# A change to a kernel

A Trainium2 kernel in raw Bass. Each change is traced through the code before it is run; then its result is given, and at the end why.

## The inputs

From the reference program:

~~~python
kernel_name = 'mk_adj_preln_d1_adj_r2_0f634a'
_drawn_inputs = setup_inputs
def setup_inputs(seed: int=0):
    np.random.seed(seed)
    _w = jnp.asarray
    def _rec_inputs():
        import jax
        import jax.numpy as jnp
        _gk = jax.random.key(seed)
        x = -0.0005207 + 1.001 * jax.random.normal(jax.random.fold_in(_gk, 1), (4096, 128), jnp.float32)
        _w = (1.0 + jnp.arange(4096, dtype=jnp.float32)) ** (-0.5)
        _w = _w / _w.mean()
        _pij = jnp.clip(0.000488281 * _w[:, None] * _w[None, :], 0.0, 1.0)
        _a = jax.random.uniform(jax.random.fold_in(_gk, 2), (4096, 4096)) < _pij
        adj = _a.astype(jnp.int32)
        return (x, adj)
    x, adj = _rec_inputs()
    def _L0_gnn_setup():
        import jax, jax.numpy as jnp
        import numpy as np
        MIN_NORM = 1e-15
        EPS = 1e-07
        MASK_FILL = -9000000000000000.0
        def logmap0(x, c):
            K = 1.0 / c
            sqrtK = K ** 0.5
            y = x[:, 1:]
            y_norm = jnp.clip(jnp.linalg.norm(y, axis=-1, keepdims=True), MIN_NORM)
            theta = jnp.clip(x[:, :1] / sqrtK, 1.0 + EPS)
            res = sqrtK * jnp.arccosh(theta) * y / y_norm
            return jnp.concatenate([jnp.zeros_like(x[:, :1]), res], axis=1)
        def proj(x, c):
            K = 1.0 / c
            y = x[:, 1:]
            x0 = jnp.sqrt(K + jnp.sum(y * y, axis=-1, keepdims=True))
            return jnp.concatenate([x0, y], axis=1)
        def expmap0(u, c):
            K = 1.0 / c
            sqrtK = K ** 0.5
            x = u[:, 1:]
            x_norm = jnp.clip(jnp.linalg.norm(x, axis=-1, keepdims=True), MIN_NORM)
            theta = x_norm / sqrtK
            res = jnp.concatenate([sqrtK * jnp.cosh(theta), sqrtK * jnp.sinh(theta) * x / x_norm], axis=1)
            return proj(res, c)
        key = jax.random.key(seed)
        k1, k2, k3, k4, k5 = jax.random.split(key, 5)
        N, D_in, D_out = (4096, 128, 128)
        x = jax.random.normal(k1, (N, D_in), dtype=jnp.float32)
        adj = jax.random.randint(k2, (N, N), 0, 2, dtype=jnp.int32)
        W_gcn = jax.random.normal(k3, (D_in - 1, D_out - 1), dtype=jnp.float32)
        std_w = 1.414 * (2.0 / (D_out + D_out)) ** 0.5
        W_att = jax.random.normal(k4, (D_out, D_out), dtype=jnp.float32) * std_w
        std_a = 1.414 * (2.0 / (2 * D_out + 1)) ** 0.5
        a_att = jax.random.normal(k5, (2 * D_out, 1), dtype=jnp.float32) * std_a
        return {'x': x, 'adj': adj, 'k': 1, 'W_gcn': W_gcn, 'W_att': W_att, 'a_att': a_att}
    _L0_gnn_all = _L0_gnn_setup()
    _L0_gnn_in = {k: v for k, v in _L0_gnn_all.items() if k in ('W_gcn', 'W_att', 'a_att')}
    del _L0_gnn_all
    return {'x': x, 'adj': adj, 'L0_gnn_W_gcn': _L0_gnn_in['W_gcn'], 'L0_gnn_W_att': _L0_gnn_in['W_att'], 'L0_gnn_a_att': _L0_gnn_in['a_att']}
def setup_inputs(seed=0):
    import zlib
    import numpy as np
    out = dict(_drawn_inputs(seed))
    spreads = {}
    factors = {}
    for name, (base, spread) in spreads.items():
        noise = np.random.default_rng([zlib.crc32(name.encode()), seed]).standard_normal(out[name].shape)
        drawn = base * np.exp(spread * noise) if base else spread * noise
        out[name] = jnp.asarray(drawn.astype(out[name].dtype))
    for name, factor in factors.items():
        out[name] = (out[name] * factor).astype(out[name].dtype)
    return out
~~~

## The kernel

This version passes the check below. Parts that the changes do not touch are left out, as marked.

~~~python
import concourse.bass as bass
from concourse import mybir
from contextlib import ExitStack
P = 128
N = 4096
F = 128
TILES = N // P
SLOT = 4096
SLOTS = 8
RING = 4
WIDE, NARROW = 8, 4
WIDES, NARROWS = 3, 2
GROUPS = WIDES + NARROWS
CHUNKS = TILES * N // SLOT
BANK = 512
BT = BANK // F
QUARTERS = 4
QT = TILES // QUARTERS
EPS = 2.0 ** -23
ROOT_EPS = (EPS * (EPS + 2.0)) ** 0.5
G_SCALE = 512.0
class Chain:
    def __init__(self, eng, sem):
        self.eng, self.sem, self.base, self.n = eng, sem, 0, 0
    def __call__(self, ins):
        self.n += 1
        ins.then_inc(self.sem, 1)
        self.eng.wait_ge(self.sem, self.base + self.n)
    def enter(self, it, per):
        self.before, self.per = self.n, per
        self.base, self.n = it * per + self.before, 0
    def leave(self, trips):
        assert self.n == self.per, self.n
        self.base, self.n = 0, self.before + trips * self.per
def layer(nc, x, adj, wg, wgT, wa, waT, a, out):
    f32, i32, bf16, f16 = mybir.dt.float32, mybir.dt.int32, mybir.dt.bfloat16, mybir.dt.float16
    ALU, ACT, AX = mybir.AluOpType, mybir.ActivationFunctionType, mybir.AxisListType
    ctx = ExitStack()
    with ctx:
        def sb(name, shape, dt=f32):
            return ctx.enter_context(nc.sbuf_tensor("sb_" + name, shape, dt))
        def sem(name):
            return ctx.enter_context(nc.semaphore(name))
        raw = sb("raw", [P, SLOTS, SLOT], i32)
        mask = sb("mask", [P, RING, SLOT], bf16)
# ... lines 46 to 83 stand in the diff
        zr = sb("zr", [1, WIDE * P], bf16)
        rden = col("rden", WIDE)
        s1, s2, erw, ey = col("s1", WIDE), col("s2", WIDE), col("erw", 2 * WIDE), col("ey", 2 * WIDE)
        eth, etm, ez, ew, elw, ef = (col(n, WIDE) for n in ("eth", "etm", "ez", "ew", "elw", "ef"))
        exn, eep, een, esh, ech = (col(n, WIDE) for n in ("exn", "eep", "een", "esh", "ech"))
        bank = [ctx.enter_context(nc.psum_tensor(f"bank{b}", [P, 512], f32)) for b in range(8)]
        acc = bank[0:2]
        E = [bank[b][:, :].rearrange("p (t f) -> p t f", f=F) for b in (2, 3)]
        junk = [bank[b][:, :].rearrange("p (t f) -> p t f", f=F) for b in (4, 5)]
# ... lines 93 to 116 stand in the diff
        erw_ready, ey_ready, ez_ready = sem("erw_ready"), sem("ey_ready"), sem("ez_ready")
        elw_ready, ef_ready, eexp_ready, o_ready = sem("elw_ready"), sem("ef_ready"), sem("eexp_ready"), sem("o_ready")
        o_stored = sem("o_stored")
        dve_step, act_step = sem("dve_step"), sem("act_step")
        def quarter(k):
            return slice(k * QT, (k + 1) * QT)
        block = ctx.enter_context(nc.Block())
        @block.sync
        def _(sp):
            for k in range(QUARTERS):
                sp.dma_start(xs[:, quarter(k), :], x[:, quarter(k), :]).then_inc(x_in[k], 16)
                if k == 0:
                    sp.wait_ge(v_copied, 1)
                    sp.dma_start(wge[1:P, 1:F], wg).then_inc(w_in, 16)
            def load(n, s):
                sp.dma_start(raw[:, s, :], adj[n]).then_inc(adj_in[s], 16)
            def store(grp, t0, nt):
                sp.wait_ge(o_ready, grp + 1)
# ... lines 135 to 142 stand in the diff
                load(SLOTS + s, s)
            with sp.Fori(1, WIDES) as g:
                for s in range(SLOTS):
                    sp.wait_ge(masks_ready, g * SLOTS + s + 1)
                    load(g * SLOTS + SLOTS + s, s)
                store(g - 1, (g - 1) * WIDE, WIDE)
            store(WIDES - 1, (WIDES - 1) * WIDE, WIDE)
            for n in range(NARROWS):
                store(WIDES + n, WIDES * WIDE + n * NARROW, NARROW)
# ... lines 152 to 165 stand in the diff
                for b in range(2):
                    r = slice(k * QT + b * BT, k * QT + (b + 1) * BT)
# ... lines 168 to 208 stand in the diff
            act.activation(lw2[:, :], w2[:, :], ACT.Ln).then_inc(ln_done, 1)
            act.wait_ge(d_ready, 1)
            act.activation(pp[:, :], dd[:, :], ACT.Exp, bias=negD[:, :]).then_inc(p_ready, 1)
# ... lines 212 to 218 stand in the diff
                    cols = slice(n * BANK, (n + 1) * BANK)
                    act.activation(numT[:, cols], acc[b][:, :], ACT.Copy)
                    last = act.activation(zr[:, cols], acc[b][0:1, :], ACT.Relu, bias=1.0, scale=-1e34)
                last.then_inc(num_ready, 1)
                act.wait_ge(mn_ready, grp + 1)
                act.activation(mn[:, 0:nt, :], mn[:, 0:nt, :], ACT.Exp).then_inc(ex_ready, 1)
                act.wait_ge(em_ready, grp + 1)
                for t in range(nt):
                    last = act.activation(junk[t // BT][:, t % BT, 1:F], hp[:, t, 1:F], ACT.Square,
                                          accum_out=s1[:, t:t + 1])
                last.then_inc(s1_ready, 1)
                act.wait_ge(erw_ready, grp + 1)
                act.activation(ey[:, 0:2 * nt], erw[:, 0:2 * nt], ACT.Sqrt)
                act.activation(eth[:, 0:nt], erw[:, 0:nt], ACT.Sqrt, bias=1.0).then_inc(ey_ready, 1)
                act.wait_ge(ez_ready, grp + 1)
                act.activation(elw[:, 0:nt], ez[:, 0:nt], ACT.Ln, bias=1.0).then_inc(elw_ready, 1)
                act.wait_ge(ef_ready, grp + 1)
                for t in range(nt):
                    last = act.activation(hp[:, t, 1:F], hp[:, t, 1:F], ACT.Sigmoid, scale=ef[:, t:t + 1])
                step(last)
                for t in range(nt):
                    last = act.activation(junk[t // BT][:, t % BT, 1:F], hp[:, t, 1:F], ACT.Square,
                                          accum_out=s2[:, t:t + 1])
                step(last)
                step(act.activation(exn[:, 0:nt], s2[:, 0:nt], ACT.Sqrt))
                act.activation(eep[:, 0:nt], exn[:, 0:nt], ACT.Exp)
                act.activation(een[:, 0:nt], exn[:, 0:nt], ACT.Exp, scale=-1.0).then_inc(eexp_ready, 1)
            with act.Fori(0, WIDES) as g:
                step.enter(g, 3)
                finish(g, WIDE, (0, 1), (g + 1) * SLOTS)
                step.leave(WIDES)
            for n in range(NARROWS):
                finish(WIDES + n, NARROW, (n,), CHUNKS - (NARROWS - 1 - n) * (CHUNKS - WIDES * SLOTS) // NARROWS)
# ... lines 252 to 314 stand in the diff
            dve.sem_inc(root_arg, 1)
            step(dve.tensor_scalar(t1[:, :], n2[:, :], 1.0 / 42.0, 1.0, ALU.mult, ALU.add))
# ... lines 317 to 323 stand in the diff
            dve.wait_ge(exps_done, 1)
            step(dve.tensor_tensor(t2[:, :], ep[:, :], en[:, :], ALU.subtract))
            step(dve.tensor_scalar(t2[:, :], t2[:, :], 0.5, None, ALU.mult))
            step(dve.scalar_tensor_tensor(t2[:, :], n2[:, :], 0.25, t2[:, :], ALU.is_ge, ALU.mult))
            step(dve.tensor_tensor(sh[:, :], t1[:, :], t2[:, :], ALU.add))
            step(dve.tensor_scalar(sh[:, :], sh[:, :], ROOT_EPS, None, ALU.max))
# ... lines 330 to 336 stand in the diff
            step(dve.tensor_tensor(z[:, :], sh[:, :], t2[:, :], ALU.add))
            step(dve.tensor_scalar(t1[:, :], z[:, :], 1.0, None, ALU.add))
            dve.tensor_scalar(w[:, :], t1[:, :], 2.0 ** 60, None, ALU.min)
            step(dve.tensor_scalar(w2[:, :], t1[:, :], 2.0 ** -60, 1.0, ALU.mult, ALU.max))
            dve.sem_inc(ln_arg, 1)
            log1p_factor(z[:, :], t2[:, :])
            step(dve.tensor_tensor(t2[:, :], t2[:, :], coef[:, :], ALU.mult))
            dve.wait_ge(ln_done, 2)
# ... lines 345 to 360 stand in the diff
            dve.wait_ge(p_ready, 1)
            step(dve.tensor_scalar(pw2[:, :].bitcast(i32), pp[:, :].bitcast(i32), 0x7F800000, None,
                                   ALU.bitwise_and))
            step(dve.tensor_scalar(qq[:, :].bitcast(i32), pp[:, :].bitcast(i32), 0x007FFFFF, 0x3F800000,
# ... lines 365 to 389 stand in the diff
                w = nt * P
                for n in range(tiles):
                    cols = slice(n * w, (n + 1) * w)
                    j = chunk * tiles + n
                    last = dve.tensor_scalar(mask[:, s % RING, cols], raw[:, s, cols], 0.0, pw2[:, j:j + 1],
                                             ALU.is_gt, ALU.mult)
                last.then_inc(masks_ready, 1)
            def divide(grp, nt):
                dve.wait_ge(e_ready, grp + 1)
                for n in range(nt // BT):
                    last = dve.reciprocal(rden[:, n * BT:(n + 1) * BT], E[n][:, :, 0])
                step(last)
                dve.wait_ge(o_stored, grp * 16 + 16)
                for n in range(nt // BT):
                    r = slice(n * BT, (n + 1) * BT)
                    last = dve.tensor_tensor(hp[:, r, :], E[n], rden[:, r].unsqueeze(2).to_broadcast([P, BT, F]),
                                             ALU.mult)
                step(last)
                dve.tensor_scalar(mn[:, 0:nt, :], hp[:, 0:nt, :], 0.0, None, ALU.min).then_inc(mn_ready, 1)
            def elu(grp, nt):
                dve.wait_ge(ex_ready, grp + 1)
                dve.scalar_tensor_tensor(hp[:, 0:nt, :], mn[:, 0:nt, :], -1.0, hp[:, 0:nt, :], ALU.add,
                                         ALU.max).then_inc(em_ready, 1)
            def root_args(grp, nt):
                dve.wait_ge(s1_ready, grp + 1)
                step(dve.tensor_scalar(erw[:, 0:nt], s1[:, 0:nt], ROOT_EPS ** 2, None, ALU.max))
                dve.tensor_scalar(erw[:, nt:2 * nt], s1[:, 0:nt], 1e-30, None, ALU.max).then_inc(erw_ready, 1)
            def log_arg(grp, nt):
                dve.wait_ge(ey_ready, grp + 1)
                step(dve.tensor_scalar(etm[:, 0:nt], eth[:, 0:nt], 1.0, None, ALU.add))
                step(dve.reciprocal(etm[:, 0:nt], etm[:, 0:nt]))
                step(dve.tensor_tensor(etm[:, 0:nt], erw[:, 0:nt], etm[:, 0:nt], ALU.mult))
                dve.tensor_tensor(ez[:, 0:nt], ey[:, 0:nt], etm[:, 0:nt], ALU.add).then_inc(ez_ready, 1)
            def log_scale(grp, nt):
                dve.wait_ge(ez_ready, grp + 1)
                log1p_factor(ez[:, 0:nt], ew[:, 0:nt])
                step(dve.reciprocal(etm[:, 0:nt], ey[:, nt:2 * nt]))
                step(dve.tensor_tensor(ew[:, 0:nt], ew[:, 0:nt], etm[:, 0:nt], ALU.mult))
                dve.wait_ge(elw_ready, grp + 1)
                dve.tensor_tensor(ef[:, 0:nt], ew[:, 0:nt], elw[:, 0:nt], ALU.mult).then_inc(ef_ready, 1)
            def output(grp, nt, t0):
                dve.wait_ge(eexp_ready, grp + 1)
                step(dve.tensor_scalar(exn[:, 0:nt], exn[:, 0:nt], 1e-15, None, ALU.max))
                dve.reciprocal(exn[:, 0:nt], exn[:, 0:nt])
                dve.tensor_tensor(ech[:, 0:nt], eep[:, 0:nt], een[:, 0:nt], ALU.add)
                step(dve.tensor_tensor(esh[:, 0:nt], eep[:, 0:nt], een[:, 0:nt], ALU.subtract))
                step(dve.scalar_tensor_tensor(esh[:, 0:nt], esh[:, 0:nt], 0.5, exn[:, 0:nt], ALU.mult, ALU.mult))
                for t in range(nt):
                    dve.scalar_tensor_tensor(hp[:, t, 1:F], hp[:, t, 1:F], esh[:, t:t + 1],
# ... lines 439 to 462 stand in the diff
                g = WIDES + n
                nt, t0 = (WIDE, (WIDES - 1) * WIDE) if n == 0 else (NARROW, (g - 1 - WIDES) * NARROW + WIDES * WIDE)
                for c in range(chunks):
                    masks(WIDES, n * chunks + c, c, NARROW, SLOT // (NARROW * P))
                    if c == 0:
                        divide(g - 1, nt)
                        elu(g - 1, nt)
                    elif c == 1:
                        root_args(g - 1, nt)
                        log_arg(g - 1, nt)
                        log_scale(g - 1, nt)
                    elif c == 2:
                        output(g - 1, nt, t0)
            g = GROUPS - 1
            divide(g, NARROW)
            elu(g, NARROW)
            root_args(g, NARROW)
            log_arg(g, NARROW)
            log_scale(g, NARROW)
            output(g, NARROW, TILES - NARROW)
        @block.tensor
# ... lines 484 to 531 stand in the diff
                        for i, b in enumerate(banks):
                            at = n * nt * P + i * BANK
                            last = pe.matmul(acc[b][:, :], g[:, j, :], mask[:, s % RING, at:at + BANK],
                                             start=(j == 0 and part == 0), stop=(j == TILES - 1 and part == 1))
                last.then_inc(masks_used, 1)
            def attend(grp, nt):
                pe.wait_ge(num_ready, grp + 1)
                for t in range(nt):
                    e = E[t // BT][:, t % BT, :]
                    rows = slice(t * P, (t + 1) * P)
                    pe.matmul(e, numT[:, rows], wae[:, :], start=True, stop=False)
# ... lines 543 to 556 stand in the diff
                for c in range(chunks):
                    gather(WIDES, n * chunks + c, c, NARROW, SLOT // (NARROW * P), (n,))
            attend(GROUPS - 1, NARROW)
STEPS = 14
def kernel(**inputs):
    import numpy as np
    import concourse.bacc as bacc
    from concourse.bass_utils import run_bass_kernel_spmd
    f = np.ascontiguousarray
    adj = np.asarray(inputs["adj"]).reshape(P, TILES, P, TILES)
    chunks, done = [], 0
    for nt in [WIDE] * WIDES + [NARROW] * NARROWS:
        tiles = SLOT // (nt * P)
        group = adj[:, done:done + nt].reshape(P, nt, P, TILES // tiles, tiles)
        chunks.append(group.transpose(3, 2, 4, 1, 0).reshape(-1, P, SLOT))
# ... lines 572 to 574 left out
    arrays = {
        "x": f(inputs["x"]).reshape(P, TILES, F),
        "adj": f(adj),
        "wg": f(wg), "wgT": f(wg.T), "wa": f(wa), "waT": f(wa.T),
        "a": f(np.asarray(inputs["L0_gnn_a_att"]).reshape(2, F).T),
# ... lines 580 to 583 left out
    out = nc.dram_tensor("out", (P, TILES * F), mybir.dt.float32, kind="ExternalOutput").ap()
    layer(nc, *args, out)
    r = run_bass_kernel_spmd(nc, [arrays], core_ids=[0])
    return r.results[0]["out"].reshape(N, F)
~~~

## The check

Each version is built for the chip and then run in the instruction-level simulator with its race detector on. The run must end, and the outputs must be finite and agree with the reference within bounds. A version can fail by a data race, a semaphore race, a deadlock, NaN or inf, wrong values, a read of memory that it has not written, or a refusal by the build. The simulator fills memory that was never written with NaN and refuses most reads of bytes that still belong to an earlier tile. The race detector takes semaphore waits and drains, with what follows from them, as order. Queue order serves between TensorE's matmuls and transposes, except in the row-tile case below; on another engine it does not order a compute instruction's write after an earlier compute instruction's read, whatever the distance. It also counts as data races, when nothing orders them, two engines on one PSUM bank and 32-partition quadrant, reads included; two matmuls from different row tiles of one tiling mode into one bank and quadrant; and two Pool instructions in which different Q7 cores both read or both write the same 16 partitions, the cores being counted from each operand's start partition. A wait on an engine's compute instruction covers its earlier compute instructions. Most reads of SBUF or PSUM bytes last written under another tensor's name are refused, padding included.

## Change 1, to the kernel above

~~~diff
--- before.py
+++ after.py
@@ -46,38 +46,41 @@
         xs = sb("xs", [P, TILES, F])
         ghi = sb("ghi", [P, TILES, F], f16)
         glo = sb("glo", [P, TILES, F], f16)
-        u = raw[:, SLOTS - 2, :].bitcast(f32).rearrange("p (t f) -> p t f", f=F)
-        pw = raw[:, SLOTS - 1, :].bitcast(f32).rearrange("p (t f) -> p t f", f=F)
         half = RING // 2
-        tmp, uT = (mask[:, h * half:(h + 1) * half, :].rearrange("p a w -> p (a w)").bitcast(f32).rearrange(
+        u, pw = (mask[:, h * half:(h + 1) * half, :].rearrange("p a w -> p (a w)").bitcast(f32).rearrange(
             "p (t f) -> p t f", f=F) for h in range(2))
+        tmp = raw[:, SLOTS - 1, :].bitcast(f32).rearrange("p (t f) -> p t f", f=F)
+        nat = ghi[:, :, :].rearrange("p (b s t) f -> p b s t f", b=2, s=2)
+        uT = glo[:, :, :].rearrange("p (b s t) f -> p b s t f", b=2, s=2)
         hp = sb("hp", [P, WIDE, F])
         mn = sb("mn", [P, WIDE, F])
         numT = mn[:, :, :].rearrange("p t f -> p (t f)")
-        ident, wge, wgeT, waTs = (hp[:, n, :] for n in range(4))
+        wge, wgeT, waTs, idf = (hp[:, n, :] for n in range(4))
+        ident = hp[:, 4, 0:F // 2].bitcast(f16)
+        wrest = hp[:, 5, :]
+        stats = hp[:, 6:8, :].rearrange("p t f -> p (t f)")[:, 0:6 * TILES].rearrange("p (t s) -> p t s", s=6)
+        wparts = sb("wparts", [P, 3, F], bf16)
         spare = numT
         ones = sb("ones", [3, P])
         wae = sb("wae", [P, F])
         a2 = sb("a2", [P, 2])
         v2 = sb("v2", [P, 2])
-        ws = sb("ws", [P, 1])
         def short(n):
             return spare[:, n * TILES:(n + 1) * TILES]
         def col(name, n=TILES, dt=f32):
             return sb(name, [P, n], dt)
-        mean, var, usum, psum2, u0 = (short(n) for n in range(5))
-        rr = col("rr", 2 * TILES)
-        y = col("y", 2 * TILES)
+        mean, var, usum, psum2, rstd = (short(n) for n in range(5))
+        rr = spare[:, 26 * TILES:28 * TILES]
+        y = spare[:, 28 * TILES:30 * TILES]
         tm, z, w, lw, lw2, w2, n2, ep, en, sh, coef = (short(n) for n in range(5, 16))
-        nn, rn, t1, t2 = col("nn"), col("rn"), col("t1"), col("t2")
-        sd = col("sd", 2 * TILES)
-        ss, dd = sd[:, 0:TILES], sd[:, TILES:]
-        kap, pp, pw2, qq, gs = col("kap"), col("pp"), col("pw2"), col("qq"), col("gs")
+        nn, rn, t1, t2, kap, dd, pp, qq, iq, gs = (short(n) for n in range(16, 26))
+        pw2 = col("pw2")
         ext = col("ext", 3)
         extT = sb("extT", [3, 1])
         exd = sb("exd", [3, 3])
         exb = col("exb", 3)
         negD = col("negD", 1)
+        hr = sb("hr", [1, F])
         hs = col("hs", 1)
         R = sb("R", [1, 3, F], bf16)
         rf = sb("rf", [1, F])
@@ -93,24 +96,27 @@
         pT = bank[0:4]
         pP = bank[4:6]
         misc = bank[6]
-        pV, pW, pS = misc[:, 0:2], misc[:, 2:4], misc[:, 32:64]
+        pV, pW = misc[:, 0:2], misc[:, 2:4]
         pE, pB = bank[7][0:3, 0:P], bank[7][:, 256:259]
-        pH, pR = bank[4][:, 0:1], bank[5][0:1, 0:F]
+        pH, pC, pR = bank[6][0:1, 128:128 + F], bank[7][:, 384:385], bank[6][0:1, 384:384 + F]
         adj_in = [sem(f"adj_in{s}") for s in range(SLOTS)]
         x_in = [sem(f"x_in{k}") for k in range(QUARTERS)]
         w_in = sem("w_in")
         zeroed, id_ready = sem("zeroed"), sem("id_ready")
-        centred, squared, var_taken, u_ready = sem("centred"), sem("squared"), sem("var_taken"), sem("u_ready")
+        rstd_arg, rstd_ready, normed, u_ready = sem("rstd_arg"), sem("rstd_ready"), sem("normed"), sem("u_ready")
+        hi_made, nat_ready = sem("hi_made"), sem("nat_ready")
         u_squared, u_taken, uT_made, uT_ready = sem("u_squared"), sem("u_taken"), sem("uT_made"), sem("uT_ready")
         v_made, v_copied, w_made, w_copied = sem("v_made"), sem("v_copied"), sem("w_made"), sem("w_copied")
-        p_made, p_copied, p_squared = sem("p_made"), sem("p_copied"), sem("p_squared")
+        split = sem("split")
+        p_made, p_squared = sem("p_made"), sem("p_squared")
         root_arg, root_done = sem("root_arg"), sem("root_done")
         ln_arg, ln_done, exps_done = sem("ln_arg"), sem("ln_done"), sem("exps_done")
-        kap_ready, ext_ready, extT_made = sem("kap_ready"), sem("ext_ready"), sem("extT_made")
+        ext_ready, extT_made = sem("ext_ready"), sem("extT_made")
         exd_ready, exb_made, d_ready, p_ready = sem("exd_ready"), sem("exb_made"), sem("d_ready"), sem("p_ready")
-        h_summed, hs_ready, r_made, r_ready = sem("h_summed"), sem("hs_ready"), sem("r_made"), sem("r_ready")
+        h_summed, hr_ready, hs_made = sem("h_summed"), sem("hr_ready"), sem("hs_made")
+        hs_ready, r_made, r_ready = sem("hs_ready"), sem("r_made"), sem("r_ready")
         g_ready, hi_ready, lo_ready = sem("g_ready"), sem("hi_ready"), sem("lo_ready")
-        prep_done = sem("prep_done")
+        tmp_free = sem("tmp_free")
         masks_ready, masks_used = sem("masks_ready"), sem("masks_used")
         num_ready, e_ready = sem("num_ready"), sem("e_ready")
         mn_ready, ex_ready, em_ready, s1_ready = sem("mn_ready"), sem("ex_ready"), sem("em_ready"), sem("s1_ready")
@@ -135,8 +141,8 @@
                 sp.dma_start(out[:, bass.ds(t0 * F, nt * F)],
                              hp[:, 0:nt, :].rearrange("p t f -> p (t f)")).then_inc(o_stored, 16)
             for s in range(SLOTS):
-                if s == SLOTS - 2:
-                    sp.wait_ge(prep_done, 1)
+                if s == SLOTS - 1:
+                    sp.wait_ge(tmp_free, 1)
                 load(s, s)
             for s in range(SLOTS):
                 sp.wait_ge(masks_ready, s + 1)
@@ -152,14 +158,40 @@
             sp.wait_ge(o_stored, 16 * (GROUPS + 1))
         @block.gpsimd
         def _(pool):
-            pool.memset(ident[:, :], 0.0).then_inc(zeroed, 1)
+            pool.memset(idf, 0.0).then_inc(zeroed, 1)
             pool.wait_ge(zeroed, 1)
-            pool.affine_select(out=ident[:, :], in_=ident[:, :], compare_op=ALU.not_equal, fill=1.0, base=0,
-                               pattern=[[-1, P]], channel_multiplier=1).then_inc(id_ready, 1)
+            pool.affine_select(out=idf, in_=idf, compare_op=ALU.not_equal, fill=1.0, base=0,
+                               pattern=[[-1, P]], channel_multiplier=1).then_inc(zeroed, 1)
             pool.memset(ones[:, :], 1.0).then_inc(id_ready, 1)
+            pool.wait_ge(zeroed, 2)
+            pool.tensor_copy(ident, idf).then_inc(id_ready, 1)
+            pool.wait_ge(w_copied, 1)
+            pool.wait_ge(w_in, 5 * 16)
+            pool.tensor_copy(wparts[:, 0, :], wge).then_inc(split, 1)
+            pool.wait_ge(split, 1)
+            pool.tensor_tensor(wrest, wge, wparts[:, 0, :], ALU.subtract).then_inc(split, 1)
+            pool.wait_ge(split, 2)
+            pool.tensor_copy(wparts[:, 1, :], wrest).then_inc(split, 1)
+            pool.wait_ge(split, 3)
+            pool.tensor_tensor(wrest, wrest, wparts[:, 1, :], ALU.subtract).then_inc(split, 1)
+            pool.wait_ge(split, 4)
+            pool.tensor_copy(wparts[:, 2, :], wrest).then_inc(split, 1)
         @block.scalar
         def _(act):
             step = Chain(act, act_step)
+            def relu(k):
+                act.wait_ge(normed, k + 1)
+                act.activation(u[:, quarter(k), :], u[:, quarter(k), :], ACT.Relu).then_inc(u_ready, 1)
+            def square(k):
+                act.wait_ge(u_ready, k + 1)
+                act.activation(tmp[:, quarter(k), :], u[:, quarter(k), :], ACT.Square).then_inc(u_squared, 1)
+            def keep_transposes(k):
+                act.wait_ge(uT_made, k + 1)
+                if k >= 2:
+                    act.wait_ge(p_made, k - 1)
+                for part in range(2):
+                    act.activation(uT[:, k % 2, part, :, :].rearrange("p t f -> p (t f)"),
+                                   pT[k % 2 * 2 + part][:, :].bitcast(f16), ACT.Copy).then_inc(uT_ready, 1)
             def keep_products(k):
                 act.wait_ge(p_made, k + 1)
                 act.wait_ge(u_taken, k + 1)
@@ -168,41 +200,39 @@
                     act.activation(pw[:, r, :].rearrange("p t f -> p (t f)"), pP[b][:, :], ACT.Copy)
                     act.activation(tmp[:, r, :].rearrange("p t f -> p (t f)"), pP[b][:, :],
                                    ACT.Square).then_inc(p_squared, 1)
-            act.dma_start(waTs[:, :], waT).then_inc(w_in, 16)
+            act.dma_start(waTs, waT).then_inc(w_in, 16)
             act.dma_start(a2[:, :], a).then_inc(w_in, 16)
             act.wait_ge(v_copied, 1)
             act.dma_start(wgeT[1:P, 1:F], wgT).then_inc(w_in, 16)
             act.dma_start(wae[1:P, 1:F], wa[1:P, 1:F]).then_inc(w_in, 16)
-            for k in range(QUARTERS):
-                q = quarter(k)
-                act.wait_ge(centred, k + 1)
-                act.activation(tmp[:, q, :], u[:, q, :], ACT.Square).then_inc(squared, 1)
-                act.wait_ge(squared, k + 1)
-                act.activation(u[:, q, :], u[:, q, :], ACT.Relu).then_inc(u_ready, 1)
-            for k in range(QUARTERS):
-                q = quarter(k)
-                act.wait_ge(var_taken, k + 1)
-                act.wait_ge(u_ready, k + 1)
-                act.activation(tmp[:, q, :], u[:, q, :], ACT.Square).then_inc(u_squared, 1)
-                act.wait_ge(uT_made, k + 1)
-                for b in range(2):
-                    act.activation(uT[:, k * QT + b * BT:k * QT + (b + 1) * BT, :].rearrange("p t f -> p (t f)"),
-                                   pT[k % 2 * 2 + b][:, :], ACT.Copy).then_inc(uT_ready, 1)
-                if k >= 1:
-                    keep_products(k - 1)
-            keep_products(QUARTERS - 1)
+            act.wait_ge(rstd_arg, 1)
+            act.activation(rstd[:, :], rstd[:, :], ACT.Sqrt).then_inc(rstd_ready, 1)
+            relu(0)
+            relu(1)
+            square(0)
+            keep_transposes(0)
+            relu(2)
+            square(1)
+            keep_transposes(1)
+            relu(3)
+            keep_products(0)
+            square(2)
+            keep_transposes(2)
+            keep_products(1)
+            square(3)
+            keep_transposes(3)
             act.wait_ge(root_arg, 1)
             act.activation(y[:, :], rr[:, :], ACT.Sqrt).then_inc(root_done, 1)
-            act.wait_ge(root_arg, 2)
-            act.activation(y[:, 0:TILES], rr[:, 0:TILES], ACT.Sqrt).then_inc(root_done, 1)
+            keep_products(2)
             act.wait_ge(ln_arg, 1)
             act.activation(lw[:, :], z[:, :], ACT.Ln, bias=1.0).then_inc(ln_done, 1)
-            act.wait_ge(root_arg, 3)
+            keep_products(3)
+            act.wait_ge(root_arg, 2)
             act.activation(nn[:, :], n2[:, :], ACT.Sqrt).then_inc(root_done, 1)
-            act.wait_ge(root_done, 3)
+            act.wait_ge(root_done, 2)
             act.activation(ep[:, :], nn[:, :], ACT.Exp)
             act.activation(en[:, :], nn[:, :], ACT.Exp, scale=-1.0).then_inc(exps_done, 1)
-            act.wait_ge(root_arg, 4)
+            act.wait_ge(root_arg, 3)
             act.activation(y[:, 0:TILES], rr[:, 0:TILES], ACT.Sqrt, scale=2.0 ** -12).then_inc(root_done, 1)
             act.wait_ge(ln_arg, 2)
             act.activation(lw[:, :], w[:, :], ACT.Ln)
@@ -212,7 +242,7 @@
             for k in range(QUARTERS):
                 q = quarter(k)
                 act.wait_ge(g_ready, k + 1)
-                act.activation(ghi[:, q, :], tmp[:, q, :], ACT.Copy).then_inc(hi_ready, 1)
+                act.activation(ghi[:, q, :], pw[:, q, :], ACT.Copy).then_inc(hi_ready, 1)
             def finish(grp, nt, banks, chunks):
                 act.wait_ge(masks_used, RING + chunks)
                 for n, b in enumerate(banks):
@@ -252,63 +282,86 @@
         @block.vector
         def _(dve):
             step = Chain(dve, dve_step)
-            dve.memset(wge[:, :], 0.0)
-            dve.memset(wgeT[:, :], 0.0)
+            dve.memset(wge, 0.0)
+            dve.memset(wgeT, 0.0)
             step(dve.memset(wae[:, :], 0.0))
             dve.memset(wae[0:1, 0:1], 1.0).then_inc(v_copied, 1)
             dve.memset(zr[:, :], 0.0).then_inc(masks_used, RING)
             dve.memset(rden[:, :], 0.0).then_inc(o_stored, 16)
             for k in range(QUARTERS):
-                q = quarter(k)
                 dve.wait_ge(x_in[k], 16)
-                step(dve.tensor_reduce(mean[:, q], xs[:, q, :], AX.X, ALU.add))
-                step(dve.tensor_scalar(mean[:, q], mean[:, q], 1.0 / F, None, ALU.mult))
-                dve.tensor_tensor(u[:, q, :], xs[:, q, :], mean[:, q].unsqueeze(2).to_broadcast([P, QT, F]),
-                                  ALU.subtract).then_inc(centred, 1)
-                if k == 0:
+                for n in range(QT):
+                    last = dve.bn_stats(stats[:, k * QT + n, :], xs[:, k * QT + n, :])
+                step(last)
+                if k == 1:
                     dve.wait_ge(v_made, 1)
                     dve.tensor_copy(v2[:, :], pV).then_inc(v_copied, 1)
-                elif k == 1:
-                    dve.wait_ge(w_made, 1)
-                    dve.tensor_copy(wge[:, 0:1], pW[:, 1:2]).then_inc(w_copied, 1)
-                    dve.tensor_copy(ws[:, :], pW[:, 0:1]).then_inc(w_copied, 1)
-            for k in range(QUARTERS):
-                q = quarter(k)
-                dve.wait_ge(squared, k + 1)
-                dve.tensor_reduce(var[:, q], tmp[:, q, :], AX.X, ALU.add).then_inc(var_taken, 1)
-            for k in range(QUARTERS):
-                q = quarter(k)
+            dve.wait_ge(w_made, 1)
+            dve.tensor_copy(wge[:, 0:1], pW[:, 1:2]).then_inc(w_copied, 1)
+            dve.tensor_tensor(mean[:, :], stats[:, :, 1], stats[:, :, 4], ALU.add)
+            dve.tensor_tensor(t2[:, :], stats[:, :, 2], stats[:, :, 5], ALU.add)
+            step(dve.tensor_tensor(t1[:, :], stats[:, :, 1], stats[:, :, 4], ALU.subtract))
+            step(dve.tensor_tensor(t1[:, :], t1[:, :], t1[:, :], ALU.mult))
+            step(dve.scalar_tensor_tensor(t1[:, :], t1[:, :], F / 4.0, t2[:, :], ALU.mult, ALU.add))
+            step(dve.tensor_scalar(var[:, :], t1[:, :], 1.0 / F, 1e-5, ALU.mult, ALU.add))
+            dve.reciprocal(rstd[:, :], var[:, :]).then_inc(rstd_arg, 1)
+            step(dve.tensor_scalar(mean[:, :], mean[:, :], 0.5, None, ALU.mult))
+            dve.wait_ge(rstd_ready, 1)
+            def norm(k):
+                for n in range(QT):
+                    t = k * QT + n
+                    last = dve.tensor_scalar(u[:, t, :], xs[:, t, :], mean[:, t:t + 1], rstd[:, t:t + 1],
+                                             ALU.subtract, ALU.mult)
+                last.then_inc(normed, 1)
+            def parts(k):
+                q, b = quarter(k), k % 2
+                dve.wait_ge(u_ready, k + 1)
+                if k >= 2:
+                    dve.wait_ge(uT_made, k - 1)
+                dve.tensor_copy(nat[:, b, 0, :, :], u[:, q, :]).then_inc(hi_made, 1)
+                dve.wait_ge(hi_made, k + 1)
+                dve.tensor_tensor(nat[:, b, 1, :, :], u[:, q, :], nat[:, b, 0, :, :],
+                                  ALU.subtract).then_inc(nat_ready, 1)
+            def u_norm(k):
                 dve.wait_ge(u_squared, k + 1)
-                dve.tensor_reduce(usum[:, q], tmp[:, q, 1:F], AX.X, ALU.add).then_inc(u_taken, 1)
-                dve.wait_ge(u_ready, k + 1)
-                step(dve.tensor_copy(u0[:, q], u[:, q, 0]))
-            step(dve.tensor_scalar(var[:, :], var[:, :], 1.0 / F, 1e-5, ALU.mult, ALU.add))
-            step(dve.reciprocal(rr[:, 0:TILES], var[:, :]))
-            step(dve.tensor_tensor(rr[:, TILES:], usum[:, :], rr[:, 0:TILES], ALU.mult))
-            step(dve.tensor_scalar(rr[:, TILES:], rr[:, TILES:], 1e-30, None, ALU.max))
+                dve.tensor_reduce(usum[:, quarter(k)], tmp[:, quarter(k), 1:F], AX.X, ALU.add).then_inc(u_taken, 1)
+            def p_norm(k):
+                dve.wait_ge(p_squared, 2 * k + 2)
+                step(dve.tensor_reduce(psum2[:, quarter(k)], tmp[:, quarter(k), 1:F], AX.X, ALU.add))
+            norm(0)
+            norm(1)
+            parts(0)
+            norm(2)
+            parts(1)
+            norm(3)
+            u_norm(0)
+            parts(2)
+            u_norm(1)
+            parts(3)
+            u_norm(2)
+            step(dve.tensor_scalar(tm[:, :], u[:, :, 0], -1.0, EPS, ALU.add, ALU.max))
+            dve.scalar_tensor_tensor(rr[:, 0:TILES], tm[:, :], 2.0, tm[:, :], ALU.add, ALU.mult)
+            u_norm(3)
+            dve.wait_ge(u_taken, QUARTERS)
+            step(dve.tensor_scalar(rr[:, TILES:], usum[:, :], 1e-30, None, ALU.max))
             dve.sem_inc(root_arg, 1)
+            p_norm(0)
             dve.wait_ge(root_done, 1)
-            step(dve.tensor_tensor(tm[:, :], u0[:, :], y[:, 0:TILES], ALU.mult))
-            step(dve.tensor_scalar(tm[:, :], tm[:, :], -1.0, EPS, ALU.add, ALU.max))
-            dve.reciprocal(t1[:, :], y[:, TILES:])
-            step(dve.scalar_tensor_tensor(rr[:, 0:TILES], tm[:, :], 2.0, tm[:, :], ALU.add, ALU.mult))
-            step(dve.tensor_tensor(coef[:, :], y[:, 0:TILES], t1[:, :], ALU.mult))
-            dve.sem_inc(root_arg, 1)
-            dve.wait_ge(root_done, 2)
             step(dve.tensor_tensor(z[:, :], tm[:, :], y[:, 0:TILES], ALU.add))
+            dve.sem_inc(ln_arg, 1)
+            p_norm(1)
+            step(dve.reciprocal(coef[:, :], y[:, TILES:]))
             def log1p_factor(z_, w_):
                 step(dve.tensor_scalar(w_, z_, 1.0, -1.0, ALU.add, ALU.add))
                 step(dve.reciprocal(w_, w_))
                 step(dve.tensor_tensor(w_, z_, w_, ALU.mult))
-            dve.sem_inc(ln_arg, 1)
-            for k in range(QUARTERS):
-                q = quarter(k)
-                dve.wait_ge(p_squared, 2 * k + 2)
-                step(dve.tensor_reduce(psum2[:, q], tmp[:, q, 1:F], AX.X, ALU.add))
             log1p_factor(z[:, :], w[:, :])
             step(dve.tensor_tensor(coef[:, :], coef[:, :], w[:, :], ALU.mult))
             dve.wait_ge(ln_done, 1)
             step(dve.tensor_tensor(coef[:, :], coef[:, :], lw[:, :], ALU.mult))
+            p_norm(2)
+            p_norm(3)
+            dve.sem_inc(tmp_free, 1)
             step(dve.tensor_tensor(n2[:, :], coef[:, :], coef[:, :], ALU.mult))
             step(dve.tensor_tensor(n2[:, :], n2[:, :], psum2[:, :], ALU.mult))
             step(dve.tensor_scalar(n2[:, :], n2[:, :], 1e-30, None, ALU.max))
@@ -317,7 +370,7 @@
             step(dve.scalar_tensor_tensor(t1[:, :], t1[:, :], 1.0 / 20.0, n2[:, :], ALU.mult, ALU.mult))
             step(dve.scalar_tensor_tensor(t1[:, :], t1[:, :], 1.0, n2[:, :], ALU.add, ALU.mult))
             step(dve.tensor_scalar(t1[:, :], t1[:, :], 1.0 / 6.0, 1.0, ALU.mult, ALU.add))
-            dve.wait_ge(root_done, 3)
+            dve.wait_ge(root_done, 2)
             dve.reciprocal(rn[:, :], nn[:, :])
             step(dve.tensor_tensor(t1[:, :], t1[:, :], nn[:, :], ALU.mult))
             step(dve.scalar_tensor_tensor(t1[:, :], n2[:, :], 0.25, t1[:, :], ALU.is_lt, ALU.mult))
@@ -330,7 +383,7 @@
             step(dve.tensor_tensor(t1[:, :], sh[:, :], sh[:, :], ALU.mult))
             step(dve.tensor_scalar(rr[:, 0:TILES], t1[:, :], 1.0, None, ALU.add))
             dve.sem_inc(root_arg, 1)
-            dve.wait_ge(root_done, 4)
+            dve.wait_ge(root_done, 3)
             step(dve.tensor_scalar(t2[:, :], y[:, 0:TILES], 64.0, 1.0, ALU.mult, ALU.add))
             step(dve.reciprocal(t2[:, :], t2[:, :]))
             step(dve.tensor_tensor(t2[:, :], t1[:, :], t2[:, :], ALU.mult))
@@ -345,16 +398,14 @@
             step(dve.tensor_tensor(lw[:, :], lw[:, :], lw2[:, :], ALU.add))
             step(dve.tensor_tensor(kap[:, :], lw[:, :], t2[:, :], ALU.mult))
             step(dve.tensor_tensor(kap[:, :], kap[:, :], rn[:, :], ALU.mult))
-            dve.sem_inc(kap_ready, 1)
-            dve.tensor_tensor(dd[:, :], kap[:, :], pw[:, :, 0], ALU.mult)
-            step(dve.tensor_tensor(ss[:, :], kap[:, :], pS, ALU.mult))
+            step(dve.tensor_tensor(dd[:, :], kap[:, :], pw[:, :, 0], ALU.mult))
             dve.tensor_reduce(ext[:, 0:1], dd[:, :], AX.X, ALU.max)
             step(dve.tensor_scalar(t1[:, :], dd[:, :], -1.0, None, ALU.mult))
             dve.tensor_reduce(ext[:, 1:2], t1[:, :], AX.X, ALU.max)
-            dve.tensor_reduce(ext[:, 2:3], sd[:, :], AX.X, ALU.max, apply_absolute_value=True).then_inc(ext_ready, 1)
+            dve.tensor_reduce(ext[:, 2:3], v2[:, :], AX.X, ALU.max, apply_absolute_value=True).then_inc(ext_ready, 1)
             dve.wait_ge(extT_made, 1)
             step(dve.tensor_reduce(extT[:, :], pE, AX.X, ALU.max))
-            dve.tensor_scalar(exd[:, :], ident[0:3, 0:3], extT[:, 0:1], None, ALU.mult).then_inc(exd_ready, 1)
+            dve.tensor_scalar(exd[:, :], idf[0:3, 0:3], extT[:, 0:1], None, ALU.mult).then_inc(exd_ready, 1)
             dve.wait_ge(exb_made, 1)
             dve.tensor_scalar(negD[:, :], pB[:, 0:1], -1.0, None, ALU.mult).then_inc(d_ready, 1)
             dve.tensor_copy(exb[:, :], pB)
@@ -365,25 +416,29 @@
                                    ALU.bitwise_and, ALU.bitwise_or))
             step(dve.tensor_scalar(qq[:, :], qq[:, :], G_SCALE, None, ALU.mult))
             step(dve.tensor_tensor(gs[:, :], qq[:, :], kap[:, :], ALU.mult))
+            dve.reciprocal(iq[:, :], qq[:, :])
             for k in range(QUARTERS):
                 q = quarter(k)
-                step(dve.tensor_tensor(tmp[:, q, :], pw[:, q, :], gs[:, q].unsqueeze(2).to_broadcast([P, QT, F]),
+                step(dve.tensor_tensor(pw[:, q, :], pw[:, q, :], gs[:, q].unsqueeze(2).to_broadcast([P, QT, F]),
                                        ALU.mult))
-                dve.tensor_copy(tmp[:, q, 0], qq[:, q]).then_inc(g_ready, 1)
-            for k in range(QUARTERS):
-                q = quarter(k)
+                dve.tensor_copy(pw[:, q, 0], qq[:, q]).then_inc(g_ready, 1)
+            def low(k):
                 dve.wait_ge(hi_ready, k + 1)
-                dve.tensor_tensor(glo[:, q, :], tmp[:, q, :], ghi[:, q, :], ALU.subtract).then_inc(lo_ready, 1)
-            dve.wait_ge(h_summed, 1)
-            step(dve.tensor_copy(hs[:, :], pH))
-            dve.memset(hs[0:1, :], float(N)).then_inc(hs_ready, 1)
-            dve.wait_ge(r_made, 1)
-            dve.wait_ge(lo_ready, QUARTERS)
-            step(dve.tensor_copy(rf[:, :], pR))
-            for n in range(3):
-                step(dve.tensor_copy(R[:, n, :], rf[:, :]))
-                step(dve.tensor_tensor(rf[:, :], rf[:, :], R[:, n, :], ALU.subtract))
-            dve.sem_inc(prep_done, 1)
+                dve.tensor_tensor(glo[:, quarter(k), :], pw[:, quarter(k), :], ghi[:, quarter(k), :],
+                                  ALU.subtract).then_inc(lo_ready, 1)
+            def row_sum():
+                dve.wait_ge(h_summed, 1)
+                dve.tensor_copy(hr[:, :], pH).then_inc(hr_ready, 1)
+                dve.wait_ge(hs_made, 1)
+                dve.tensor_copy(hs[:, :], pC).then_inc(hs_ready, 1)
+                dve.wait_ge(r_made, 1)
+                step(dve.tensor_copy(rf[:, :], pR))
+                for n in range(3):
+                    last = dve.tensor_copy(R[:, n, :], rf[:, :])
+                    if n < 2:
+                        step(last)
+                        step(dve.tensor_tensor(rf[:, :], rf[:, :], R[:, n, :], ALU.subtract))
+                last.then_inc(r_ready, 1)
             def masks(turn, s, chunk, nt, tiles):
                 dve.wait_ge(adj_in[s], turn * 16 + 16)
                 dve.wait_ge(masks_used, turn * SLOTS + s + 1)
@@ -439,24 +494,33 @@
                                              xs[:, t0 + t, 1:F], ALU.mult, ALU.add)
                 dve.scalar_tensor_tensor(hp[:, 0:nt, 0], ech[:, 0:nt], 0.5,
                                          xs[:, bass.ds(t0, nt), 0], ALU.mult, ALU.add).then_inc(o_ready, 1)
-            def wide(grp, before):
+            def wide(grp):
                 for s in range(SLOTS):
                     masks(grp, s, s, WIDE, SLOT // (WIDE * P))
-                    if before and s == 1:
+                    if s == 2:
                         divide(grp - 1, WIDE)
-                    elif before and s == 2:
+                    elif s == 3:
                         elu(grp - 1, WIDE)
-                    elif before and s == 3:
+                    elif s == 4:
                         root_args(grp - 1, WIDE)
-                    elif before and s == 4:
+                    elif s == 5:
                         log_arg(grp - 1, WIDE)
                         log_scale(grp - 1, WIDE)
-                    elif before and s == 6:
+                    elif s == 7:
                         output(grp - 1, WIDE, (grp - 1) * WIDE)
-            wide(0, False)
+            for s in range(SLOTS):
+                if s < half:
+                    for k in range(s * QUARTERS // half, (s + 1) * QUARTERS // half):
+                        low(k)
+                if s == half:
+                    dve.wait_ge(lo_ready, QUARTERS)
+                    dve.wait_ge(h_summed, 1)
+                masks(0, s, s, WIDE, SLOT // (WIDE * P))
+                if s == half:
+                    row_sum()
             with dve.Fori(1, WIDES) as g:
                 step.enter(g - 1, STEPS)
-                wide(g, True)
+                wide(g)
                 step.leave(WIDES - 1)
             chunks = SLOTS // NARROWS
             for n in range(NARROWS):
@@ -484,48 +548,53 @@
         def _(pe):
             pe.wait_ge(id_ready, 2)
             pe.wait_ge(w_in, 5 * 16)
-            pe.matmul(pV, waTs[:, :], a2[:, :], start=True, stop=True).then_inc(v_made, 1)
+            pe.matmul(pV, waTs, a2[:, :], start=True, stop=True).then_inc(v_made, 1)
             pe.wait_ge(v_copied, 2)
-            pe.matmul(pW, wgeT[:, :], v2[:, :], start=True, stop=True).then_inc(w_made, 1)
+            pe.matmul(pW, wgeT, v2[:, :], start=True, stop=True).then_inc(w_made, 1)
             def transposes(k):
-                pe.wait_ge(u_ready, k + 1)
+                pe.wait_ge(nat_ready, k + 1)
                 if k >= 2:
                     pe.wait_ge(uT_ready, 2 * (k - 1))
-                for n in range(QT):
-                    last = pe.transpose(pT[k % 2 * 2 + n // BT][:, n % BT * P:(n % BT + 1) * P],
-                                        u[:, k * QT + n, :], ident[:, :])
+                for part in range(2):
+                    to = pT[k % 2 * 2 + part][:, :].bitcast(f16)
+                    for n in range(QT):
+                        last = pe.transpose(to[:, n * P:(n + 1) * P], nat[:, k % 2, part, n, :], ident)
                 last.then_inc(uT_made, 1)
             def products(k):
                 pe.wait_ge(uT_ready, 2 * k + 2)
                 if k == 0:
-                    pe.wait_ge(w_copied, 2)
+                    pe.wait_ge(split, 5)
                 else:
                     pe.wait_ge(p_squared, 2 * k)
                 for n in range(QT):
-                    t = k * QT + n
-                    pe.matmul(pS[:, t:t + 1], uT[:, t, :], ws[:, :], start=True, stop=True)
-                    last = pe.matmul(pP[n // BT][:, n % BT * F:(n % BT + 1) * F], uT[:, t, :], wge[:, :],
-                                     start=True, stop=True)
+                    to = pP[n // BT][:, n % BT * F:(n % BT + 1) * F]
+                    for i in range(6):
+                        last = pe.matmul(to, uT[:, k % 2, i // 3, n, :], wparts[:, i % 3, :],
+                                         start=(i == 0), stop=(i == 5))
                 last.then_inc(p_made, 1)
             transposes(0)
             for k in range(1, QUARTERS):
                 transposes(k)
                 products(k - 1)
             products(QUARTERS - 1)
-            pe.wait_ge(kap_ready, 1)
-            pe.wait_ge(p_squared, 2 * QUARTERS)
-            for t in range(TILES):
-                last = pe.matmul(pH, pw[:, t, :], kap[:, t:t + 1], start=(t == 0), stop=(t == TILES - 1))
-            last.then_inc(h_summed, 1)
             pe.wait_ge(ext_ready, 1)
-            pe.transpose(pE, ext[:, :], ident[:, :]).then_inc(extT_made, 1)
+            pe.transpose(pE, ext[:, :], idf).then_inc(extT_made, 1)
             pe.wait_ge(exd_ready, 1)
             pe.matmul(pB, ones[:, :], exd[:, :], start=True, stop=True).then_inc(exb_made, 1)
-            pe.wait_ge(hs_ready, 1)
-            pe.matmul(pR, hs[:, :], wae[:, :], start=True, stop=True).then_inc(r_made, 1)
-            pe.wait_ge(prep_done, 1)
-            def gather(turn, s, chunk, nt, tiles, banks):
+            for t in range(TILES):
+                if t % QT == 0:
+                    pe.wait_ge(g_ready, t // QT + 1)
+                last = pe.matmul(pH, iq[:, t:t + 1], pw[:, t, :], start=(t == 0), stop=(t == TILES - 1))
+            last.then_inc(h_summed, 1)
+            def row_sum():
+                pe.wait_ge(hr_ready, 1)
+                pe.matmul(pC, hr[:, :], ones[0:1, 0:1], start=True, stop=True).then_inc(hs_made, 1)
+                pe.wait_ge(hs_ready, 1)
+                pe.matmul(pR, hs[:, :], wae[:, :], start=True, stop=True).then_inc(r_made, 1)
+            def gather(turn, s, chunk, nt, tiles, banks, first=False):
                 pe.wait_ge(masks_ready, turn * SLOTS + s + 1)
+                if first:
+                    pe.wait_ge(lo_ready, min(s, QUARTERS - 1) + 1)
                 for n in range(tiles):
                     j = chunk * tiles + n
                     for part, g in enumerate((ghi, glo)):
@@ -543,14 +612,15 @@
                     for part in range(3):
                         last = pe.matmul(e, zr[0:1, rows], R[0:1, part, :], start=False, stop=(part == 2))
                 last.then_inc(e_ready, 1)
-            def wide(grp, before):
-                if before:
-                    attend(grp - 1, WIDE)
+            for s in range(SLOTS):
+                gather(0, s, s, WIDE, SLOT // (WIDE * P), (0, 1), first=True)
+                if s == half:
+                    row_sum()
+            pe.wait_ge(r_ready, 1)
+            with pe.Fori(1, WIDES) as g:
+                attend(g - 1, WIDE)
                 for s in range(SLOTS):
-                    gather(grp, s, s, WIDE, SLOT // (WIDE * P), (0, 1))
-            wide(0, False)
-            with pe.Fori(1, WIDES) as g:
-                wide(g, True)
+                    gather(g, s, s, WIDE, SLOT // (WIDE * P), (0, 1))
             chunks = SLOTS // NARROWS
             for n in range(NARROWS):
                 attend(WIDES + n - 1, WIDE if n == 0 else NARROW)
~~~

### Trace

1. Hunks in diff order.
 - Buffers: `u`, `pw` move to `mask` halves, `tmp` to `raw` slot 7, `nat` to `ghi`, `uT` to `glo`. `ident` (f16), `idf`, `wrest`, `stats` live in `hp`. `wparts`, `hr` are new. Most columns become `short(n)` slices of `mn`.
 - PSUM: `pH`, `pR` in bank 6; `pC` in bank 7; `pS` gone.
 - Semaphores: `rstd_arg`, `rstd_ready`, `normed`, `hi_made`, `nat_ready`, `split`, `hr_ready`, `hs_made`, `tmp_free` added.
 - SP waits `tmp_free` before slot 7. Pool makes identities and splits `wge`.
 - ACT: rstd root, reordered quarters, `ghi` from `pw`.
 - DVE: `bn_stats`, normalised `u`, hi/lo parts, `iq`, `low`, `row_sum`, shifted group stages.
 - PE: f16 transposes, six-term products, `pH` as a row, `row_sum`, `first`.

2. Layout. `mn` holds 1024 words, 32 shorts. Used: 0-4, 5-15, 16-25, 26:28, 28:30, all disjoint. `hp`: `wge` 0, `wgeT` 1, `waTs` 2, `idf` 3, `ident` 4, `wrest` 5, `stats` 192 words of 256 in rows 6-7. SBUF growth is 768+512 bytes against more than that removed. `pw2`, which the mask loop reads to the end, remains a separate column, so `numT` does not destroy it.

3. Pool. `zeroed` reaches 1, then 2, before `tensor_copy(ident, idf)`; `id_ready` counts `ones` and `ident`, so PE's wait for 2 covers both. Splitting waits `w_copied` 1 (which covers DVE's memsets) and `w_in` 80. Five DMAs increment `w_in`, and every waiter wants the full 80. Each split instruction waits on the preceding one through `split` 1 to 4; PE waits 5. All operands begin at partition 0, so the cores match.

4. Statistics. `bn_stats` gives count, mean and count times variance for the even and odd elements; the Trainium skill does not describe that layout, but indices 1, 4, 2, 5 fit it. Mean is half the sum. The combined M2 adds 64*64/128 = 32 = `F / 4.0` times the squared difference. Dividing by F and adding 1e-5, then reciprocal and root, gives rstd. `t2` is unstepped, but the next `step` on DVE covers it. `rstd_arg` orders ACT's in-place root and `rstd_ready` the return.

5. Could the reordered quarters deadlock?
 - DVE: norm0, norm1, parts0, norm2, parts1, norm3, u_norm0, parts2, u_norm1, parts3, u_norm2, u_norm3.
 - ACT: relu0, relu1, square0, kt0, relu2, square1, kt1, relu3, kp0, square2, kt2, kp1, square3, kt3, root, kp2, Ln, kp3.
 - PE: T0, T1, P0, T2, P1, T3, P2, P3.
 kt0 needs `uT_made` 1, which needs `nat_ready` 1 from parts0, after relu0. kp0 needs P0 (`uT_ready` 2, `split` 5) and u_norm0 (square0). parts2 needs relu2 and T0. u_norm2 needs square2, after kp0. kt2 needs T2 and `p_made` 1. kp1 needs P1, with `uT_ready` 4 and `p_squared` 2. kt3 needs T3 and `p_made` 2. The root needs u_norm3, whose square3 is already issued. P3 needs `p_squared` 6 from kp2, and kp2 needs P2 and u_norm2. The order drains.

6. Reuse inside those quarters. `nat` buffer 0 is rewritten by parts2 after `uT_made` 1; buffer 1 by parts3 after 2. kt2 overwrites `uT` buffer 0 after P0. T2 rewrites banks 0,1 after `uT_ready` 2. P1 rewrites banks 4,5 after kp0's two squares. `tmp` quarter k is rewritten only after `u_taken` k+1.

7. f16 transposes. Eight outputs of 128 f16 fill 2048 bytes, one bank. Output dtype equals input dtype, runs are even and word aligned; the Trainium skill's PSUM page says each element then lands at its own address, and nothing accumulates there. ACT may read f16 from PSUM. Products use f16 stationary with bf16 moving, the pairing of `gather`. Six terms carry `start` on i=0 only, and each 128-column group ends before the next begins, so clearing bits in the bank harms no open sum. Two f16 parts of `u` and three bf16 parts of the weight keep about 22 and 24 bits.

8. Scalar chain. With `u` normalised, `tm = max(u0 - 1, EPS)` and `coef = 1/|u|` need no rstd. `root_arg` now counts 1, 2, 3 and `root_done` 1, 2, 3; each wait was renumbered on both sides. `rr` and `y` are rewritten only after their readers were waited for. `u[:, :, 0]` is read after `u_ready` 4 in parts3.

9. `ext[:, 2:3]` now reduces `v2`, not scores. Is a bound lost? Only `pB[:, 0:1]` feeds `negD`; `exb` is copied and has no reader in the printed code. The value is finite, so nothing changes.

10. `tmp_free` comes after the stepped p_norm(3), which follows kp3. No later line touches `tmp`; the slot 7 load is ordered.

11. Row sum. `pw` becomes P·kap·qq with column 0 set to qq; `iq` times it gives kap·P and 1, so `pH` column 0 sums to 4096, replacing the old memset. `iq` is unstepped, but PE waits a later DVE increment, `g_ready` 1. `pC` turns the row to a column with K=1, and `pR` is [1, F]. Banks: DVE's `pB` reads precede `hr_ready`, on which PE waits before `pC`; its `pH` read precedes `hs_ready`, on which PE waits before `pR`. DVE's `pW` read reaches PE through Pool and `split` before `pH`.

12. Masks over live bytes. Slots 0,1 cover `u`, whose ACT readers were waited through `u_squared`, DVE readers by later steps. Slots 2,3 cover `pw` quarters 0,1 and 2,3. At s=0 DVE runs low(0), low(1); at s=1 low(2), low(3). At s=2 it waits `lo_ready` 4 and `h_summed` 1, closing its own reads and PE's; `hi_ready` 4 closes ACT's.

13. First gathers. s=0,1 use tiles 0-7 and wait `lo_ready` 1,2; s=2 uses 8-11 and waits 3; s=4 uses 16-19 and waits 4; s=7 uses 28-31. Every part is present, and DVE's `hi_ready` wait carries `ghi`. `low` overwrites `uT` after all products. Could `row_sum` lock? DVE issues masks(0,2) before it, PE does gather(0,2) before its own, and `masks_used` starts at 4. Neither waits on s=3, so it proceeds. `r_ready` follows the last `R` copy and precedes every attend.

14. Later groups. ACT writes `numT` after `masks_used` 12, past PE's `iq` reads. Stages at s=2,3,4,5,7 keep their order; steps are 2+1+3+5+3 = 14 = `STEPS`. The store of group g-1 waits `o_ready`, after that iteration's loads, and masks at s=7 do not depend on it. divide(1) at s=2 waits `o_stored` 32, given by store 0. No cycle. hp's setup readers all finished earlier.

15. Weighing. No fault was found. The riskiest access is masks(0,2) overwriting `pw` while PE sums it, closed by `dve.wait_ge(h_summed, 1)` with `dve.wait_ge(lo_ready, QUARTERS)`. The residual risk is the `bn_stats` layout and f16 precision. The forecast is a pass.

Verdict before the run: it passes the check (chance of passing: 87 in 100).

### Result

The version passed the check.

## Why change 1 passed

A near version deadlocked:

~~~text
DeadlockException: Deadlock detected!
simulate(): machine quiescent with 17 timeline(s) still parked — deadlock:
  Core 0: DVE waits for an instruction of its own.
  The program has branches, so an instruction said to be still to come may never run.
  Core 0: DVE is stuck at I-705 (EventSemaphore, just before kernel.py:449): lo_ready (Sem151) is 3 and must be >= 4. DVE I-727 (TensorTensor, kernel.py:427) would add 1, but comes 13 instructions after this wait, on the same 
~~~

From that version to this one:

~~~diff
--- before.py
+++ after.py
@@ -510,8 +510,10 @@
                         output(grp - 1, WIDE, (grp - 1) * WIDE)
             for s in range(SLOTS):
-                if s < QUARTERS:
-                    low(s)
+                if s < half:
+                    for k in range(s * QUARTERS // half, (s + 1) * QUARTERS // half):
+                        low(k)
                 if s == half:
                     dve.wait_ge(lo_ready, QUARTERS)
+                    dve.wait_ge(h_summed, 1)
                 masks(0, s, s, WIDE, SLOT // (WIDE * P))
                 if s == half:
~~~

The risk is the new aliasing. `pw` is the second half of `mask`, so slots 2 and 3 hold `pw` until `low` and the row sum have read it. `masks(0, 2, ...)` overwrites slot 2, hence the waits at `s == half`, with `half` = 2.

The rule, from the code: DVE runs its stream in order, so the four `lo_ready` increments it waits for must be issued before the wait. Here `range(s * QUARTERS // half, (s + 1) * QUARTERS // half)` gives k = 0, 1 at s = 0 and 2, 3 at s = 1. All four `low` calls therefore precede `dve.wait_ge(lo_ready, QUARTERS)`.

The near version called `low(s)` for s = 0 to 3. At s = 2 only three had been issued, and `low(3)` belonged to the next trip. The message says this: `lo_ready` is 3 and must be 4, and DVE's own I-727 comes 13 instructions after the wait.

The added `dve.wait_ge(h_summed, 1)` orders PE's `iq` by `pw` matmuls before the overwrite. It cannot lock: those matmuls need only `g_ready`, already issued, and stand before PE's first `gather`. The near version lacked this wait; its run stopped first, so the likely race on `pw` was not run.

On a chip. No chip run of this version is shown, and a pass in the simulator leaves that open.

The trace in hindsight. The forecast was right. Step 12 decided it: it runs `low` by hand, two quarters at s = 0 and two at s = 1, then closes DVE's and PE's reads of `pw` before slot 2 is overwritten. Step 13 adds that `row_sum` cannot lock. Recounted: 1796 bytes of columns removed against 1280 added, and 14 steps per group. The `bn_stats` layout in step 4 was inferred from the indices; the pass settles it for the simulator, together with the f16 precision doubt. Step 9 rested on printed lines only for `exb` having no reader.

To carry over. When setup data is moved into slots that the main loop will overwrite, check that every reader is waited for before the overwrite, and count that the same engine issues all the increments it waits for ahead of that wait.
